# A change to a kernel

A Trainium2 kernel in Tile. Each change is traced through the code before it is run; then its result is given, and at the end why.

## The inputs

The reference program's inputs, by name, type and shape:

~~~text
x: float32 [16, 256, 28, 28]
L0_conv_centroids1: float32 [256, 16, 9]
L0_conv_wsub1: float32 [256, 9, 256]
L0_conv_bn1_gamma: float32 [256]
L0_conv_bn1_beta: float32 [256]
L0_conv_bn1_mean: float32 [256]
L0_conv_bn1_var: float32 [256]
L0_conv_centroids2: float32 [256, 16, 9]
L0_conv_wsub2: float32 [256, 9, 256]
L0_conv_bn2_gamma: float32 [256]
L0_conv_bn2_beta: float32 [256]
L0_conv_bn2_mean: float32 [256]
L0_conv_bn2_var: float32 [256]
L0_conv_se_w1: float32 [256, 16]
L0_conv_se_b1: float32 [16]
L0_conv_se_w2: float32 [16, 256]
L0_conv_se_b2: float32 [256]
~~~

## The kernel

This version passes the check below. Parts that the changes do not touch are left out, as marked.

~~~python
from contextlib import ExitStack
import concourse.bass as bass
import concourse.tile as tile
from concourse import mybir
from concourse.masks import make_block_diagonal
from concourse._compat import with_exitstack
F32 = mybir.dt.float32
I32 = mybir.dt.int32
U32 = mybir.dt.uint32
AF = mybir.ActivationFunctionType
ALU = mybir.AluOpType
AX = mybir.AxisListType
PSUM = bass.MemoryType.PSUM
DRAM = bass.MemoryType.DRAM
P = 128
H = W = 28
HW = H * W
PW = 30
NPAD = PW * PW
RT = 14
N = RT * W
PTW = RT * PW
K = 16
S = 9
NS = 9
NST = 18
GN_EPS = 1e-5
BN_EPS = 1e-5
SHIFT = 75.0
LIM = 1.0e36
CLIM = 64.0
MAPC = 7
HROW = NPAD - 1
NPT = 2
NQ = {"pair": 14, "one": 4}
KO = (8, 4, 5, 6, 7, 0, 1, 2, 3)
BLOCKS = ((0, 0), (0, 1), (1, 1), (1, 0))
SLOTS = {"A11": (0, 0), "A12": (1, 0), "S3": (0, 1), "A22": (1, 1), "S1": None, "S2": None, "S4": None}
PRODUCTS = (
    (5, "A11", 0, KO), (6, "S1", 0, KO[:8]), (7, "S1", 0, KO[8:]), (8, "S3", 1, KO), (9, "S2", 0, KO),
    (10, "S4", 2, KO), (11, "A12", 3, KO), (12, "A22", 0, KO),
)
ROLES = {
    ("lg", 0): (0, 1), ("lg", 1): (2, 3), ("lg", 2): (3, 1), ("lg", 3): (0, 2),
    "nb": 0, ("na", 0): 1, ("na", 1): 2, ("na", 2): 3, ("na", 3): 1, "acc": (2, 3), "small": (1, 2),
}
LAST = {0: (12, 2.05), 1: (8, 2.05), 2: (10, 2.05), 3: (11, 2.9)}
ORDER = (2, 3, 0, 1, 2)
def digits(h):
    g, j = h & 7, h >> 3
    return g >> 1, g & 1, j >> 2, j & 3
def tap_row(s):
    dy, dx = divmod(s, 3)
    return dy + (0, 8, 3)[dx]
BIAS_ROW = 11
def rows_of(m, c, a):
    r, c4, mm = c >> 1, 2 * (c & 1) + a, m & 3
    return r, c4, mm, 16 * r + 4 * mm + c4, 16 * (1 - r) + 4 * mm + c4
# ... lines 59 to 79 left out
):
    nc = tc.nc
    B, C, _ = x.shape
    NB = C // P
    RED = se_w1.shape[1]
    const = ctx.enter_context(tc.tile_pool(name="const", bufs=1))
    dram = ctx.enter_context(tc.tile_pool(name="dram", bufs=1, space=DRAM))
    small = ctx.enter_context(tc.tile_pool(name="small", bufs=2))
    p_ring = ctx.enter_context(tc.tile_pool(name="p_ring", bufs=1, space=PSUM))
    gmat = const.tile([P, P], F32, name="gmat")
# ... lines 90 to 92 left out
    def banks(name, step=None, role=None):
        if step is None:
            spin[0] = (spin[0] + 1) % 4
            tag = spin[0]
        else:
            tag = ((0, 1, 2, 3), (1, 0, 2, 3))[step // 2 % 2][role]
        return p_ring.tile([P, 2, 512], F32, tag=f"ps{tag}", name=name)
    def bank(name, step=None, role=None):
        return banks(name, step, role)[:, 0, :]
    def view(t, off, dims):
        return bass.AP(t.tensor, t.offset + off, [list(d) for d in dims])
    home1 = [dram.tile([C, 2, HROW], F32, name=f"home1_{b}") for b in range(B)]
    home2 = [dram.tile([C, 2, HROW], F32, name=f"home2_{b}") for b in range(B)]
    home1.append(dram.tile([C, 2, HROW], F32, name="home1_x"))
    home2.append(dram.tile([C, 2, HROW], F32, name="home2_x"))
    d_wd = [dram.tile([P, 1024], F32, name=f"d_wd{l}") for l in range(2)]
    d_cwa = dram.tile([P, 1024], F32, name="d_cwa")
    d_cwb = dram.tile([P, 1024], F32, name="d_cwb")
    d_sk = dram.tile([C, S * K], F32, name="d_sk")
    d_ks = dram.tile([C, S * K], F32, name="d_ks")
    d_wa = dram.tile([2 * C, 4 * C], F32, name="d_wa")
    d_wb = dram.tile([C, C], F32, name="d_wb")
    d_ws = {n: dram.tile([P, NS, P], F32, name=f"d_w{n}") for n in ("S1", "S2", "S3", "S4")}
    d_sc = dram.tile([1, C], F32, name="d_sc")
    d_h0 = dram.tile([C, NPAD], F32, name="d_h0")
    nc.scalar.preload_act_table_set("natural_log_exp_and_others")
    io = ctx.enter_context(tc.tile_pool(name="io", bufs=1))
    wpool = ctx.enter_context(tc.tile_pool(name="wpool", bufs=1))
    epool = ctx.enter_context(tc.tile_pool(name="epool", bufs=6))
    rpool = ctx.enter_context(tc.tile_pool(name="rpool", bufs=2))
    xs = {}
    def load_x(b, spare=False):
        if spare:
            t = epool.tile([P, 4, N], F32, tag="e", name="e").rearrange("p i n -> p (i n)")
            t = t.rearrange("p (b n) -> p b n", b=NB)
        else:
            t = io.tile([P, NB, HW], F32, tag="xt", name="xt")
        nc.sync.dma_start(t, x[b].rearrange("(b p) n -> p b n", p=P))
        xs[b] = t
    def load_x0(k):
        if k == 0:
            xs[0] = io.tile([P, NB, HW], F32, tag="xt", name="xt")
        nc.sync.dma_start(xs[0][:, k], x[0, k * P : (k + 1) * P])
    load_x0(0)
    def load(ap, name, eng=None):
        t = const.tile(list(ap.shape), ap.dtype, name=name)
        (eng or nc.sync).dma_start(t, ap)
        return t
    wts = {}
    def load_wd(l, hh, eng=None):
        t = wpool.tile([P, 4, 4, 32], F32, tag=f"wd{hh}", name=f"wd{hh}")
        src = wd1 if l is None else d_wd[l]
        (eng or nc.sync).dma_start(t.rearrange("p a b c -> p (a b c)"), src[:, 512 * hh : 512 * hh + 512])
        wts["wd", hh] = t
    def load_cw(l, hh, eng=None):
        for n, src in (("cwa", cwa1 if l == 0 else d_cwa), ("cwb", cwb1 if l == 0 else d_cwb)):
            t = wpool.tile([P, 4, 4, 32], F32, tag=f"{n}{hh}", name=f"{n}{hh}")
            (eng or nc.sync).dma_start(t.rearrange("p a b c -> p (a b c)"), src[:, 512 * hh : 512 * hh + 512])
            wts[n, hh] = t
    wl = {n: wpool.tile([P, NS, P], F32, name=f"w_{n}") for n in SLOTS}
    def load_w(l, n, eng=None):
        hh, o = SLOTS[n]
        t = wl[n]
        eng = eng or nc.sync
        if l == 0:
            eng.dma_start(t, ws1[:, NS * hh : NS * hh + NS, o * P : (o + 1) * P])
        else:
            eng.dma_start(t[:, 0:8, :], view(d_wa, hh * 8 * P * C + o * P, [[C, P], [P * C, 8], [1, P]]))
            eng.dma_start(t[:, 8, :], d_wb[hh * P : hh * P + P, o * P : (o + 1) * P])
    def load_s(n):
        nc.sync.dma_start(wl[n], d_ws[n])
    def combine(n):
        a, b, op = {
            "S1": ("S3", "A22", ALU.add), "S2": ("S1", "A11", ALU.subtract),
            "S4": ("A12", "S2", ALU.subtract), "S3": ("A11", "S3", ALU.subtract),
        }[n]
        (nc.gpsimd if n in ("S2", "S4") else nc.vector).tensor_tensor(wl[n], wl[a], wl[b], op)
# ... lines 170 to 177 left out
    w1_sb = const.tile([P, NB, 2 * RED], F32, name="w1_sb")
    w2_sb = const.tile([2 * RED, P], F32, name="w2_sb")
    b1_sb = const.tile([2 * RED, 1], F32, name="b1_sb")
    halves = const.tile([2 * RED, NB], F32, name="halves")
# ... lines 182 to 184 left out
    def load_se():
        for k in range(NB):
            nc.sync.dma_start(w1_sb[:, :, k * RED : (k + 1) * RED], se_w1.rearrange("(b p) r -> p b r", p=P))
            nc.sync.dma_start(w2_sb[k * RED : (k + 1) * RED], se_w2[:, k * P : (k + 1) * P])
            nc.sync.dma_start(b1_sb[k * RED : (k + 1) * RED], se_b1.rearrange("(p o) -> p o", o=1))
    m_lo, m_hi, zero = kst[:, 0:1], kst[:, 1:2], kst[:, 2:3]
# ... lines 191 to 195 left out
    pts = [const.tile([P, 8, PTW], F32, name=f"pt{i}") for i in range(NPT)]
    hpads = [io.tile([P, NPAD], F32, tag="pc", name="hpad", bufs=4) for _ in range(NB)]
    xpads = [io.tile([P, NPAD], F32, tag="pc", name="xpad", bufs=4) for _ in range(NB)]
    qs = {
        "pair": [const.tile([P, 2, N], F32, name=f"qp{i}") for i in range(NQ["pair"])],
        "one": [const.tile([P, N], F32, name=f"qo{i}") for i in range(NQ["one"])],
    }
    nc.gpsimd.tensor_scalar(gmat, gmat, 1.0 / 8.0, None, op0=ALU.mult)
    mhalf = const.tile([P, NB], F32, name="mhalf")
# ... lines 205 to 207 left out
    def rsqrt(dst, src, eps, n):
        t = small.tile([P, n], F32, name="rs_t")
        nc.gpsimd.tensor_scalar(t, src, eps, None, op0=ALU.add)
        nc.gpsimd.tensor_tensor(dst, t, mhalf[:, :n], ALU.pow)
    nb2_sb = const.tile([P, NB], F32, name="nb2_sb")
    half_sum = const.tile([P, N], F32, name="half_sum")
    wsum = const.tile([P, 8 * B], F32, name="wsum")
    bn = []
    def setup_bn():
        nc.vector.tensor_scalar_mul(nb2_sb, vecs[:, :, 8], -1.0)
        for l in range(2):
            ga, be, mu, va = (vecs[:, :, 4 * l + i] for i in range(4))
            sc = const.tile([P, NB], F32, name=f"bnsc{l}")
            sh = const.tile([P, NB], F32, name=f"bnsh{l}")
            rsqrt(sc, va, BN_EPS, NB)
            nc.vector.tensor_mul(sc, sc, ga)
            nc.vector.tensor_mul(sh, mu, sc)
            nc.vector.tensor_sub(sh, be, sh)
            bn.append((sc, sh))
    cst = const.tile([P, 64], F32, name="cst")
    def small_bank(name, step):
        return bank(name, step, step and ROLES["small"][step % 2])
    def center_sq(wf, c0, w, eng=None):
        sq = rpool.tile([P, N], F32, tag="r", name="sq")
        (eng or nc.vector).tensor_mul(sq[:, :w], wf[:, c0 : c0 + w], wf[:, c0 : c0 + w])
        return sq
    def center_add(wf, c0, w, sq, step=None):
        ps = small_bank("sqp", step)
        nc.tensor.matmul(ps[:, :w], lhsT=nhalf_sb, rhs=sq[:, :w], start=True, stop=True)
        nc.vector.tensor_add(wf[:, c0 : c0 + w], wf[:, c0 : c0 + w], ps[:, :w])
    def center_mean(wf, n, eng=None):
        g = wf.rearrange("p (g k) -> p g k", k=K)
        nc.vector.tensor_reduce(cst[:, : n // K], g, axis=AX.X, op=ALU.add)
        nc.vector.tensor_scalar_mul(cst[:, : n // K], cst[:, : n // K], 1.0 / K)
        (eng or nc.vector).tensor_sub(g, g, cst[:, : n // K].unsqueeze(2).to_broadcast([P, n // K, K]))
    def center(wf, n):
        for c0 in range(0, n, 256):
            center_add(wf, c0, 256, center_sq(wf, c0, 256))
        center_mean(wf, n)
    def keep_wd(hh):
        nc.gpsimd.dma_start(d_wd[0][:, 512 * hh : 512 * hh + 512], wts["wd", hh].rearrange("p a b c -> p (a b c)"))
    nrm = const.tile([P, B + 1, 3, NB], F32, name="nrm")
    gst = {}
    def gn_stats(b, k):
        if k == 0:
            gst[b] = (
                small.tile([P, NB, 2, 6], F32, name="gn_st"),
                small.tile([P, NB, 2], F32, name="gn_mv"),
            )
        st, mv = gst[b]
        for i in range(2):
            nc.vector.bn_stats(st[:, k, i, :], xs[b][:, k, i * (HW // 2) : (i + 1) * (HW // 2)])
        nc.vector.bn_aggr(mv[:, k, :], st[:, k])
    def gn_mean(b, k0=0, n=NB, step=None):
# ... lines 262 to 266 left out
        gm = small.tile([P, NB, 2], F32, name="gn_gm")
        nc.vector.tensor_copy(gm[:, :n].rearrange("p b t -> p (b t)"), ps)
        dv = small.tile([P, NB], F32, name="gn_dv")
# ... lines 270 to 273 left out
    def gn_var(b, k0=0, n=NB, step=None):
        gm, dv = gst.pop((b, "m"))
        ps = small_bank("gnp", step)[:, :n]
        nc.tensor.matmul(ps, lhsT=gmat, rhs=dv[:, :n], start=True, stop=True)
        var = small.tile([P, NB], F32, name="gn_var")
        nc.vector.tensor_add(var[:, :n], gm[:, :n, 1], ps)
        mean, rstd, shift = (nrm[:, b, i, k0 : k0 + n] for i in range(3))
        nc.vector.tensor_copy(mean, gm[:, :n, 0])
        rsqrt(rstd, var[:, :n], GN_EPS, n)
        nc.gpsimd.tensor_tensor(shift, mean, rstd, ALU.mult)
        nc.gpsimd.tensor_scalar(shift, shift, -1.0, None, op0=ALU.mult)
    def grid(t):
        return t.rearrange("p (r w) -> p r w", w=PW)
    def gn_apply(b, k):
        nc.scalar.activation(
            grid(xpads[k])[:, 1 : H + 1, 1 : W + 1], xs[b][:, k].rearrange("p (r w) -> p r w", w=W), AF.Identity,
            bias=nrm[:, b, 2, k : k + 1], scale=nrm[:, b, 1, k : k + 1],
        )
    def twice(t):
        return view(t, 0, [t.ap[0], [1, 2], [1, HROW]])
    def to_home1(b, k, half=None):
        if k == NB - 1:
            xs.pop(b)
        p0, p1 = (0, P) if half is None else (64 * half, 64 * half + 64)
        nc.sync.dma_start(home1[b][k * P + p0 : k * P + p1], twice(xpads[k][p0:p1]))
    def patches(u, p, single=None):
        hm = (home1 if u["l"] == 0 else home2)[u["b"]]
        at0 = ((u["hh"] * P + 8 * 8 * p) * 2) * HROW + RT * u["t"] * PW
# ... lines 302 to 311 left out
    def logits(u, mm):
        bs = []
        for i in range(4):
            if i % 2 == 0:
                bs.append(banks("lg", u["step"] and u["step"] + mm // 2, ROLES["lg", mm][i // 2]))
            bk = bs[-1][:, i % 2, :]
            for c in range(4):
                nc.tensor.matmul(
# ... lines 320 to 325 left out
    def exps(u, mm):
        eg = epool.tile([P, 4, N], F32, tag="e", name="e")
        for i, bk in enumerate(u.pop(("lg", mm))):
            nc.scalar.activation(eg[:, 2 * i : 2 * i + 2, :], bk[:, :, :N], AF.Exp, scale=2.0)
        u["e", mm] = eg
    def wide_copy(u, mm):
        eg = epool.tile([P, 4, N], F32, tag="e", name="e")
        for i, bk in enumerate(u.pop(("lg", mm))):
            nc.scalar.copy(eg[:, 2 * i : 2 * i + 2, :], bk[:, :, :N])
        u["e", mm] = eg
    def wide_turn(u, mm):
        z = io.tile([P, 4 * N], F32, tag="pb", name="z")
        nc.vector.transpose(z, u["e", mm].rearrange("p i n -> p (i n)"))
        u["z", mm] = z
    def wide_max(u, mm):
        z = u["z", mm]
        mx = small.tile([P, N // 4], F32, name="mx", bufs=1)
        zk = z.rearrange("p (g k) -> p g k", k=K)
        nc.vector.tensor_reduce(mx, zk, axis=AX.X, op=ALU.max)
        u["z", mm] = z, mx
    def wide_sub(u, mm):
        z, mx = u["z", mm]
        zk = z.rearrange("p (g k) -> p g k", k=K)
        nc.gpsimd.tensor_tensor(zk, zk, mx.unsqueeze(2).to_broadcast([P, N // 4, K]), ALU.subtract)
    def wide_back(u, mm):
        z, _ = u.pop(("z", mm))
        nc.vector.transpose(u["e", mm].rearrange("p i n -> p (i n)"), z)
    def wide_exp(u, mm):
        eg = u["e", mm].rearrange("p i n -> p (i n)")
        nc.scalar.activation(eg, eg, AF.Exp, scale=2.0)
    def num_a(u, mm):
        bs = banks("na", u["step"] and u["step"] + 2, ROLES["na", mm])
        es = u["e", mm]
        for i in range(4):
            for r in range(2):
                nc.tensor.matmul(
                    bs[32 * i : 32 * i + 32, r, :N],
                    lhsT=wts["cwa", u["hh"]][64 * r : 64 * r + 64, mm, i, :],
                    rhs=es[64 * r : 64 * r + 64, i, :],
                    start=True, stop=True,
                )
        u["na", mm] = bs
    def num_b(u):
        bs = banks("nb", u["step"] and u["step"] + 2, ROLES["nb"])
        for mm in range(4):
            es = u["e", mm]
            for i in range(4):
                for r in range(2):
                    nc.tensor.matmul(
                        bs[32 * i : 32 * i + 32, r, :N],
                        lhsT=wts["cwb", u["hh"]][64 * r : 64 * r + 64, mm, i, :],
                        rhs=es[64 * r : 64 * r + 64, i, :],
                        start=(mm == 0), stop=(mm == 3),
                    )
        u["nb"] = bs
    def den_b(u):
        b0, b1 = u["nb"][:, 0], u["nb"][:, 1]
        r, w = rpool.tile([P, N], F32, tag="r", name="r"), u["w"]
        nc.vector.tensor_scalar(r, b0[:, :N], m_hi, None, op0=ALU.mult)
        nc.vector.scalar_tensor_tensor(
            r, b1[:, :N], m_lo, r, op0=ALU.mult, op1=ALU.add, accum_out=wsum[:, w : w + 1]
        )
        u["r"] = r
    def split_b(u):
        q = qs["one"][u["qi", 4]]
        nc.scalar.activation(q, u["nb"][:, 0, :N], AF.Identity, bias=zero, scale=m_lo)
        u["q", 8] = q
    def join_b(u):
        q = u["q", 8]
        nc.vector.scalar_tensor_tensor(q, u.pop("nb")[:, 1, :N], m_hi, q, op0=ALU.mult, op1=ALU.add)
    def recip_dve(u):
        nc.vector.reciprocal(u["r"], u["r"])
    def mask_of(k):
        if k == 8:
            return [(xx + 16) % 32 for xx in range(32)]
        mm, r = divmod(k, 2)
        return [16 * (1 - r) + 4 * mm + (xx >> 3) for xx in range(32)]
    def spread(u, mm):
        if mm == 4:
            rb = rpool.tile([P, N], F32, tag="rb1", name="rb1", bufs=1)
            nc.vector.stream_shuffle(rb, u["r"], mask_of(8))
        else:
            rb = rpool.tile([P, 2, N], F32, tag="rb", name="rb", bufs=4)
            for r in range(2):
                nc.vector.stream_shuffle(rb[:, r, :], u["r"], mask_of(2 * mm + r))
        u["rb", mm] = rb
    def pair(u, mm):
        return qs["pair"][u["qi", mm]]
    def scale_q(u, mm):
        q = u["q", 8] if mm == 4 else pair(u, mm)
        nc.gpsimd.tensor_tensor(q, q, u.pop(("rb", mm)), ALU.mult)
    def copy_a(u, mm):
        for r in range(2):
            u["q", 2 * mm + r] = pair(u, mm)[:, r, :]
        nc.scalar.copy(pair(u, mm), u.pop(("na", mm))[:, :, :N])
    def scale_a(u, mm):
        rb = u.pop(("rb", mm))
        for r in range(2):
            u["q", 2 * mm + r] = pair(u, mm)[:, r, :]
        nc.vector.tensor_mul(pair(u, mm), u.pop(("na", mm))[:, :, :N], rb)
    accs = {}
    def product(key, us, w, ks, first=True, last=True, step=None):
        if first:
            accs[key] = bank("acc", step, step and ROLES["acc"][step % 2])
        for n, k in enumerate(ks):
            nc.tensor.matmul(
                accs[key][:, :N], lhsT=wl[w][:, k, :], rhs=us["q", k],
                start=first and n == 0, stop=last and n == len(ks) - 1,
            )
    def mix(out_u, mm, in0, in1):
        if mm == 4:
            nc.gpsimd.tensor_tensor(out_u["q", 8], in0["q", 8], in1["q", 8], ALU.subtract)
        else:
            nc.gpsimd.tensor_tensor(pair(out_u, mm), pair(in0, mm), pair(in1, mm), ALU.subtract)
    ys = {}
    def region(l, b, o, t):
        if l == 0:
            return grid(hpads[o])[:, 1 + RT * t : 1 + RT * t + RT, 1 : W + 1]
        if (b, o) not in ys:
            ys[b, o] = io.tile([P, HW], F32, tag="pc", name="y", bufs=4)
        return ys[b, o][:, N * t : N * t + N]
    def acc_of(l, key):
        a = accs[key][:, :N]
        return a.rearrange("p (r w) -> p r w", w=W) if l == 0 else a
    def half(l):
        return half_sum.rearrange("p (r w) -> p r w", w=W) if l == 0 else half_sum
    def place(l, b, o):
        return half(l) if o is None else region(l, b, *o)
    def acc_copy(l, b, dst, key):
        nc.scalar.copy(place(l, b, dst), acc_of(l, key))
        accs.pop(key)
    def acc_add(l, b, dst, key, other=(), op=ALU.add, pop=True):
        other = place(l, b, dst if other == () else other)
        if op == ALU.add:
            nc.vector.tensor_tensor(place(l, b, dst), acc_of(l, key), other, op)
        else:
            nc.vector.tensor_tensor(place(l, b, dst), other, acc_of(l, key), op)
        if pop:
            accs.pop(key)
    def reg_add(l, b, dst, a0, a1):
        nc.gpsimd.tensor_tensor(place(l, b, dst), place(l, b, a0), place(l, b, a1), ALU.add)
    def norm_out(l, b, o, t, src=None):
# ... lines 468 to 472 left out
        else:
            if (b, "sum") not in ys:
                ys[b, "sum"] = small.tile([P, NB, 2], F32, name="ysum")
# ... lines 476 to 479 left out
    def norm_both(b, o):
        sc, sh = bn[1]
        if o == 0:
            ys[b, "sum"] = small.tile([P, NB, 2], F32, name="ysum")
        nc.scalar.activation(
            ys[b, o], ys[b, o], AF.Identity, bias=sh[:, o : o + 1], scale=sc[:, o : o + 1],
            accum_out=ys[b, "sum"][:, o, 0:1],
        )
    idx = {}
    def to_home2(b, o, r, src=None):
        nc.gpsimd.indirect_dma_start(
            out=home2[b].rearrange("c u n -> (c u) n"),
            out_offset=bass.IndirectOffsetOnAxis(ap=idx["col", o, 5 + r][:, 0:1], axis=0),
            in_=(hpads[o] if src is None else src)[:, r : r + HROW], in_offset=None,
        )
    score = const.tile([P, NB], F32, name="score")
    posn = const.tile([P, NB], F32, name="posn")
    csum = const.tile([P, NB], F32, name="csum")
    def code_load(o):
        c2 = io.tile([P, 1568], F32, tag="pb", name="c2")
        nc.sync.dma_start(c2[:, : S * K], sk2[o * P : (o + 1) * P, :])
        idx["c2"] = c2
    def code_spread(o):
        c2 = idx.pop("c2")
        mean = small.tile([P, S], F32, name="cmean")
# ... lines 505 to 508 left out
        m2 = small.tile([P, 1], F32, name="cm2")
# ... lines 510 to 515 left out
        pk = small.tile([P, K], F32, name="pk")
# ... lines 517 to 520 left out
    def rank_score(o):
        nc.vector.tensor_reduce(score[:, o : o + 1], hpads[o], axis=AX.X, op=ALU.max)
        nc.vector.tensor_scalar_mul(score[:, o : o + 1], score[:, o : o + 1], posn[:, o : o + 1])
        wide = small.tile([P, 32], F32, name="score_w")
        nc.vector.tensor_copy(wide, score[:, o : o + 1].to_broadcast([P, 32]))
        turned = small.tile([P, 32], F32, name="score_t")
        nc.vector.transpose(turned, wide)
        idx["turned", o] = turned
    def rank_keep(o):
        nc.sync.dma_start(view(d_sc, o * P, [[32, 4], [1, 32]]), idx["turned", o][::32, :])
    def h0_keep(o):
        nc.sync.dma_start(d_h0[o * P : (o + 1) * P, :], hpads[o])
    def rank_row():
        row = io.tile([P, 1568], F32, tag="pb", name="row")
        nc.sync.dma_start(row[:, :C], view(d_sc, 0, [[0, P], [1, C]]))
        nc.sync.dma_start(row[:, C : 3 * C], before)
        idx["row"] = row
    def rank_make(o):
        row = idx["row"]
        eq, gt = row[:, 768:1024], (row[:, 1024:1280] if o else row[:, 1280:1536])
        s = score[:, o : o + 1]
        nc.vector.tensor_scalar(eq, row[:, :C], s, None, op0=ALU.is_equal)
        nc.vector.tensor_scalar(gt, row[:, :C], s, None, op0=ALU.is_gt)
        nc.gpsimd.tensor_tensor(eq, eq, row[:, C * (1 + o) : C * (2 + o)], ALU.mult)
        nc.gpsimd.tensor_tensor(gt, gt, eq, ALU.add)
    def rank_sum(o):
        gt = idx["row"][:, 1024:1280] if o else idx["row"][:, 1280:1536]
        rf = small.tile([P, 1], F32, name="rf")
        nc.vector.tensor_reduce(rf, gt, axis=AX.X, op=ALU.add)
        ri = small.tile([P, 1], U32, name="ri", bufs=2)
        nc.vector.tensor_copy(ri, rf)
        idx["rank", o] = ri
    def rank_look(o):
        t = const.tile([P, MAPC], U32, name=f"idx{o}")
        nc.gpsimd.indirect_dma_start(
            out=t, out_offset=None, in_=ids,
            in_offset=bass.IndirectOffsetOnAxis(ap=idx["rank", o][:, 0:1], axis=0),
        )
        idx[o] = t
    def rank_cols(o):
        for col in range(MAPC):
            c = const.tile([P, 1], U32, name=f"col{o}{col}")
            nc.gpsimd.tensor_copy(c, idx[o][:, col : col + 1])
            idx["col", o, col] = c
    def scatter(dst, col, o, src):
        nc.gpsimd.indirect_dma_start(
            out=dst, out_offset=bass.IndirectOffsetOnAxis(ap=idx["col", o, col][:, 0:1], axis=0),
            in_=src, in_offset=None,
        )
    pw = {}
    def stage():
        pw["st"] = io.tile([P, 1568], F32, tag="pb", name="st")
        return pw["st"]
    def h0_load(o):
        nc.sync.dma_start(stage()[:, :NPAD], d_h0[o * P : (o + 1) * P, :])
    def h0_put(o, r):
        to_home2(0, o, r, pw["st"])
    def codes_load(o):
        st = stage()
        nc.sync.dma_start(st[:, : S * K], sk2[o * P : (o + 1) * P, :])
        nc.sync.dma_start(st[:, 256 : 256 + S * K], ks2[o * P : (o + 1) * P, :])
    def codes_put(o, i):
        scatter((d_sk, d_ks)[i], i, o, pw["st"][:, 256 * i : 256 * i + S * K])
    def sub_load(o, part):
        n = 4 * C if part < 2 else C
        nc.sync.dma_start(stage()[:, :n], wsub2[o * P : (o + 1) * P, part * 4 * C : part * 4 * C + n])
    def sub_put(o, part):
        n = 4 * C if part < 2 else C
        scatter(d_wa if part < 2 else d_wb, 2 + part, o, pw["st"][:, :n])
    def prep_wd0():
        st = stage()
        nc.gpsimd.memset(st[:, :512], 0.0)
        for s in range(S):
            nc.sync.dma_start(
                st[tap_row(s) :: 16, :512].rearrange("p (a k) -> p a k", k=K),
                view(d_sk, s * K, [[S * K, 8], [8 * S * K, 32], [1, K]]),
            )
    def prep_wd1():
        st = pw["st"]
        f = st[:, 512:1536].rearrange("p (g a k) -> p g a k", a=2, k=K)
        for a in range(2):
            nc.vector.tensor_scalar(
                f[:, :, a, :], st[:, :512].rearrange("p (g k) -> p g k", k=K),
                m_wd[:, a : a + 1], None, op0=ALU.mult,
            )
    def prep_wd2(part):
        pw["sq"] = center_sq(pw["st"][:, 512:1536], 384 * part, min(384, 1024 - 384 * part), nc.gpsimd)
    def prep_wd3(part, step):
        center_add(pw["st"][:, 512:1536], 384 * part, min(384, 1024 - 384 * part), pw["sq"], step)
    def prep_wd4():
        st = pw.pop("st")
        center_mean(st[:, 512:1536], 1024, nc.gpsimd)
        f = st[:, 512:1536].rearrange("p (g n) -> p g n", n=32)
        nc.gpsimd.tensor_sub(f, f, kbias.unsqueeze(1).to_broadcast([P, 32, 32]))
        nc.sync.dma_start(d_wd[1], st[:, 512:1536])
    def prep_cw0():
        st = stage()
        for g in range(8):
            nc.sync.dma_start(
                st[16 * g : 16 * g + 16, : 32 * S].rearrange("p (g s) -> p g s", s=S),
                view(d_ks, g * 32 * S * K, [[S, K], [S * K, 32], [1, S]]),
            )
    def prep_cwa():
        st = pw["st"]
        src = st[:, : 32 * S].rearrange("p (g s) -> p g s", s=S)
        f = st[:, 512:1536].rearrange("p (g n) -> p g n", n=32)
        for c in range(4):
            nc.vector.tensor_scalar(f[:, :, 8 * c : 8 * c + 8], src[:, :, 0:8], m_cw[:, c : c + 1], None, op0=ALU.mult)
        nc.sync.dma_start(d_cwa, st[:, 512:1536])
    def prep_cwb(part):
        st = pw["st"]
        src = st[:, : 32 * S].rearrange("p (m i s) -> p m i s", i=4, s=S)
        f = st[:, 512:1536].rearrange("p (m i n) -> p m i n", i=4, n=32)
        for m in range(2 * part, 2 * part + 2):
            nc.gpsimd.tensor_copy(f[:, m], m_b[:, m % 4, :].unsqueeze(1).to_broadcast([P, 4, 32]))
            nc.gpsimd.tensor_mul(f[:, m], f[:, m], src[:, m, :, 8:9].to_broadcast([P, 4, 32]))
            nc.gpsimd.tensor_add(f[:, m], f[:, m], ones_b[:, m % 4, :].unsqueeze(1).to_broadcast([P, 4, 32]))
        if part == 3:
            pw.pop("st")
            nc.sync.dma_start(d_cwb, st[:, 512:1536])
# ... lines 641 to 643 left out
        for hh in range(2):
# ... lines 645 to 653 left out
    def sums_put(k0):
        st = pw.pop("st")
        n = min(2, NS - k0)
        f = {w: st[:, 256 * i : 256 * i + P * n] for i, w in enumerate(("A11", "A21", "A12", "A22", "S1"))}
        for dst, a, b, op in (
            ("S1", "A21", "A22", ALU.add), ("A21", "A11", "A21", ALU.subtract),
            ("A22", "S1", "A11", ALU.subtract), ("A12", "A12", "A22", ALU.subtract),
        ):
            nc.gpsimd.tensor_tensor(f[dst], f[a], f[b], op)
        for n0, w in (("S1", "S1"), ("S3", "A21"), ("S2", "A22"), ("S4", "A12")):
            nc.sync.dma_start(d_ws[n0][:, k0 : k0 + n, :], f[w].rearrange("p (s n) -> p s n", n=P))
    se = {}
    def se_hidden(b, step=None):
# ... lines 667 to 674 left out
        hid = small.tile([2 * RED, 1], F32, name="se_hid")
        nc.scalar.activation(hid, ps, AF.Relu, bias=b1_sb, scale=1.0 / HW)
        se[b] = small.tile([2 * RED, NB], F32, name="se_hh")
        nc.scalar.activation(se[b], halves, AF.Copy, scale=hid)
    def se_gate(b, step=None):
        ps = small_bank("sep", step)[:, :NB]
        nc.tensor.matmul(ps, lhsT=w2_sb, rhs=se[b], start=True, stop=True)
        gt = small.tile([P, NB], F32, name="se_gt")
        for k in range(NB):
            nc.scalar.activation(
                gt[:, k : k + 1], ps[:, k : k + 1], AF.Exp, bias=nb2_sb[:, k : k + 1], scale=-1.0
            )
        se[b] = gt
    def se_recip(b):
        nc.vector.tensor_scalar_add(se[b], se[b], 1.0)
        nc.vector.reciprocal(se[b], se[b])
    def finish_gate(b, k):
        y = ys[b, k]
        nc.scalar.activation(y, y, AF.Copy, scale=se[b][:, k : k + 1])
    def finish_norm(b, k):
        if k == 0:
            if b == B - 1:
                ys[b, "t"] = epool.tile([P, 4, N], F32, tag="e", name="xn").rearrange("p i n -> p (i n)")
            else:
                ys[b, "t"] = io.tile([P, 1568], F32, tag="pb", name="xn")
        nc.scalar.activation(
            ys[b, "t"][:, HW * k : HW * k + HW], xs[b][:, k], AF.Identity,
            bias=nrm[:, b, 2, k : k + 1], scale=nrm[:, b, 1, k : k + 1],
        )
    def finish_sum(b, k):
        nc.gpsimd.tensor_tensor(ys[b, k], ys[b, k], ys[b, "t"][:, HW * k : HW * k + HW], ALU.add)
        if k == NB - 1:
            ys.pop((b, "t"))
    def finish_relu(b, k):
        nc.scalar.activation(ys[b, k], ys[b, k], AF.Relu)
    def finish_add(b, k):
        nc.gpsimd.tensor_tensor(ys[b, k], ys[b, k], xs[b][:, k], ALU.add)
    def finish_fast(b, k):
        y = ys[b, k]
        t = ys[b, "t"][:, HW * k : HW * k + HW]
        nc.vector.scalar_tensor_tensor(y, y, se[b][:, k : k + 1], t, op0=ALU.mult, op1=ALU.add)
        if k == NB - 1:
            ys.pop((b, "t"))
        nc.vector.scalar_tensor_tensor(y, y, 0.0, xs[b][:, k], op0=ALU.max, op1=ALU.add)
    def store(b, k, dst=None, eng=None):
        (eng or nc.sync).dma_start(out[b, k * P : (k + 1) * P, :] if dst is None else dst, ys.pop((b, k)))
        if k == NB - 1:
            se.pop(b)
            xs.pop(b)
            ys.pop((b, "sum"))
    fl = const.tile([P, 4], F32, name="fl")
    fi = const.tile([1, 1], I32, name="fi")
    def flags():
        ok = epool.tile([P, 4, N], F32, tag="e", name="ok").rearrange("p i n -> p (i n)")
        ok = ok[:, : 16 * B].rearrange("p (a n) -> p a n", a=2)
        nc.vector.tensor_scalar(ok[:, 0], wsum, LIM, None, op0=ALU.is_le)
        nc.vector.tensor_scalar(ok[:, 1], wsum, 0.0, None, op0=ALU.is_ge)
        nc.vector.tensor_reduce(fl[:, 0:1], ok.rearrange("p a n -> p (a n)"), axis=AX.X, op=ALU.min)
        nc.vector.tensor_scalar(fl[:, 0:1], fl[:, 0:1], -1.0, 1.0, op0=ALU.mult, op1=ALU.add)
        nc.vector.tensor_reduce(fl[:, 2:3], csum, axis=AX.X, op=ALU.max)
        nc.vector.tensor_scalar(fl[:, 2:3], fl[:, 2:3], CLIM, None, op0=ALU.is_gt)
        nc.vector.tensor_add(fl[:, 0:1], fl[:, 0:1], fl[:, 2:3])
        nc.vector.memset(fl[:, 3:4], 1.0)
    def flag_sum():
        ps = bank("flp")[:, :1]
        nc.tensor.matmul(ps[0:1], lhsT=fl[:, 3:4], rhs=fl[:, 0:1], start=True, stop=True)
        nc.vector.tensor_copy(fi, ps[0:1])
    jobs = {}
    def at(cl, sub, f, *a, **kw):
        jobs.setdefault((cl, sub), []).append((f, a, kw))
    blocks = []
    for l in range(2):
        for b in range(B):
            for r, (hh, t) in enumerate(BLOCKS):
                blocks.append({"l": l, "b": b, "t": t, "hh": hh, "r": r, "step": 2 * len(blocks)})
    homes = []
    for j, u in enumerate(blocks):
        gi, g = 8 * (j // 4), 2 * j
        for mm in range(5):
            kind = "one" if mm == 4 else "pair"
            homes.append(((g + 2, 2.1) if 2 <= mm < 4 else (g + 2, 1.2), 1, j, mm, kind))
            homes.append(((gi + LAST[u["r"]][0], LAST[u["r"]][1] + 0.01 * ORDER[mm]), 0, j, mm, kind))
    free = {kind: list(range(n)) for kind, n in NQ.items()}
    for _, alloc, j, mm, kind in sorted(homes):
        if alloc:
            blocks[j]["qi", mm] = free[kind].pop(0)
        else:
            free[kind].append(blocks[j]["qi", mm])
    for j, u in enumerate(blocks):
        g = 2 * j
        u["w"] = j
        wide = u["l"] == 1 and u["hh"] == 0
        for p in range(2):
            u["pt", p] = pts[p]
            at(g + p - NPT, 0.5, patches, u, p, nc.gpsimd if 0 < g + p < 5 else None)
            for q in range(2):
                mm = 2 * p + q
                at(g + p, 0.1 + 0.1 * q, logits, u, mm)
                if wide and mm == 0:
                    at(g, 0.12, wide_copy, u, mm)
                    at(g, 0.9, wide_turn, u, mm)
                    at(g + 1, 0.03, wide_max, u, mm)
                    at(g + 1, 0.03, wide_sub, u, mm)
                    at(g + 1, 0.06, wide_back, u, mm)
                    at(g + 1, 0.9, wide_exp, u, mm)
                else:
                    at(g + p, 0.12 + 0.1 * q, exps, u, mm)
        copied = (0, 1)
        at(g + 2, 1.2, num_b, u)
        for mm in range(4):
            at(g + 2, 1.25 + 0.02 * mm, num_a, u, mm)
            if mm in copied:
                at(g + 2, 1.26 + 0.02 * mm, copy_a, u, mm)
        at(g + 2, 1.4, den_b, u)
        at(g + 2, 1.45, split_b, u)
        at(g + 2, 1.5, recip_dve, u)
        for mm in (2, 3):
            if mm not in copied:
                at(g + 2, 2.1 + 0.02 * mm, spread, u, mm)
                at(g + 2, 2.1 + 0.02 * mm, scale_a, u, mm)
        at(g + 2, 2.3, join_b, u)
        for mm in (4, *copied):
            at(g + 3, 0.04, spread, u, mm)
            at(g + 3, 0.04, scale_q, u, mm)
    for l in range(2):
        for b in range(B):
            n = l * B + b
            g = 8 * n
            us = blocks[4 * n : 4 * n + 4]
            for c, w, r, ks in PRODUCTS:
                at(g + c, 2.0, product, (n, c), us[r], w, ks, step=g + c)
            for mm in (4, 2, 3, 0, 1):
                at(g + 5, 2.5, mix, us[0], mm, us[1], us[0])
                at(*((g + 6, 2.2) if 2 <= mm < 4 else (g + 7, 1.75)), mix, us[1], mm, us[2], us[1])
                at(*((g + 7, 2.6) if n < B - 1 else (g + 8, 1.0)), mix, us[0], mm, us[2], us[0])
                at(g + 10, 1.0, mix, us[0], mm, us[0], us[3])
            c11, c12, c21, c22 = (0, 0), (0, 1), (1, 0), (1, 1)
            at(g + 6, 0.0, acc_copy, l, b, c11, (n, 5))
            at(g + 7, 0.0, acc_copy, l, b, None, (n, 6))
            at(g + 8, 0.0, acc_add, l, b, None, (n, 7))
            at(g + 9, 0.0, acc_add, l, b, c21, (n, 8), c11)
            at(g + 10, 0.0, acc_add, l, b, c22, (n, 9), c11, pop=False)
            at(g + 10, 0.01, acc_add, l, b, c21, (n, 9))
            at(g + 10, 0.05, reg_add, l, b, c12, c22, None)
            at(g + 10, 0.06, reg_add, l, b, c22, c21, None)
            at(g + 11, 0.0, acc_add, l, b, c12, (n, 10))
            at(g + 12, 0.0, acc_add, l, b, c11, (n, 11))
            at(g + 13, 0.0, acc_add, l, b, c21, (n, 12), op=ALU.subtract)
            if l == 0 or b == B - 1:
                at(g + 11, 1.9, norm_out, l, b, *c12)
                at(g + 11, 1.91, norm_out, l, b, *c22)
                at(g + 12, 1.46, norm_out, l, b, *c11)
                at(g + 13, 0.3, norm_out, l, b, *c21)
            else:
                for o in range(NB):
                    at(g + 12 + o, 0.3 if o else 1.46, norm_both, b, o)
            if l == 0:
                for o in range(2):
                    if b == 0:
                        at(g + 13, 0.35, rank_score, o)
                        at(g + 13, 0.6, rank_keep, o)
                        at(g + 12 + 2 * o, 0.65 if o else 1.93, h0_keep, o)
                    else:
                        for r in range(2):
                            at(g + 12 + o + (o and r), (1.72, 2.3)[r] if o == 0 else (1.805, 2.9)[r], to_home2, b, o, r)
                if b + 1 < B:
                    at(*((g - 1, 2.6) if b else (2, 1.65)), load_x, b + 1)
                    for q in range(NB):
                        at(g + (1 + q if b else 3), 0.3, gn_stats, b + 1, q)
                    at(g + 3, 2.1, gn_mean, b + 1, step=g + 3)
                    at(g + 4, 2.4, gn_var, b + 1, step=g + 4)
                    for q in range(NB):
                        at(g + 5, 0.9 if b else 0.3, gn_apply, b + 1, q)
                        at(g + 5, 1.9 if b or q else 0.9, to_home1, b + 1, q)
            else:
                last = b == B - 1
                at(*((g + 11, 0.6) if last else (g + 13, 2.6)), load_x, b, last)
                at(g + 13, 2.1, se_hidden, b, g + 13)
                at(*((g + 14, 1.05, se_gate, b, g + 14) if last else (g + 16, 2.4, se_gate, b, g + 16)))
                at(*((g + 14, 1.05) if last else (g + 17, 0.02)), se_recip, b)
                for q in range(NB):
                    at(*((g + 12, 0.4) if last else (g + 19, 0.9)), finish_norm, b, q)
                    if not last:
                        at(g + 18, 1.9, finish_gate, b, q)
                        at(g + 20, 0.05, finish_sum, b, q)
# ... lines 860 to 865 left out
                if b == B - 1:
                    at(g + 11, 0.65, flags)
# ... lines 868 to 874 left out
    for hh in range(2):
# ... lines 876 to 880 left out
    for o in range(2):
        at(15, 1.9, rank_make, o)
        at(17, 0.3, rank_sum, o)
        at(17, 1.805, rank_look, o)
# ... lines 885 to 922 left out
    def norm0(k):
        gn_stats(0, k)
        gn_mean(0, k, 1)
        gn_var(0, k, 1)
        gn_apply(0, k)
    def center_wd(hh):
        center(wts["wd", hh].rearrange("p a b c -> p (a b c)"), 512)
# ... lines 930 to 946 left out
    with tc.If(rv > 0):
        with tc.For_i(0, B, 1) as it:
            t = io.tile([P, NB, HW], F32, tag="xt", name="xt")
            nc.gpsimd.dma_start(t, x[bass.ds(it, 1)].rearrange("o (b p) n -> p (o b) n", p=P))
            xs[B] = t
            hpads[:] = [io.tile([P, NPAD], F32, tag="pc", name="hpad", bufs=4) for _ in range(NB)]
            xpads[:] = [io.tile([P, NPAD], F32, tag="pc", name="xpad", bufs=4) for _ in range(NB)]
# ... lines 954 to 962 left out
            for l in range(2):
# ... lines 964 to 969 left out
                for t2 in range(2):
                    us = []
                    for hh in range(2):
# ... lines 973 to 976 left out
                        for mm in range(4):
# ... lines 978 to 982 left out
                            wide_turn(u, mm)
                            wide_max(u, mm)
                            wide_sub(u, mm)
                            wide_back(u, mm)
                            wide_exp(u, mm)
                        num_b(u)
                        den_b(u)
                        split_b(u)
                        join_b(u)
                        recip_dve(u)
                        spread(u, 4)
                        scale_q(u, 4)
                        for mm in range(4):
                            spread(u, mm)
                            num_a(u, mm)
                            scale_a(u, mm)
                    for o in range(2):
# ... lines 1000 to 1016 left out
_NAMES = ("L0_conv_centroids", "L0_conv_wsub")
# ... lines 1018 to 1030 left out
    before = np.zeros((P, 2, ch), np.float32)
    for c0 in range(ch):
        i, a, m, c = digits(c0)
        r, c4, mm, rn, rs = rows_of(m, c, a)
        hh = m >> 2
# ... lines 1036 to 1076 left out
def kernel(**inputs):
# ... lines 1078 to 1083 left out
    args = [nc.dram_tensor(n, a.shape, _mybir.dt.from_np(a.dtype), kind="ExternalInput").ap() for n, a in arrays.items()]
    flat = arrays["in_x"].shape
    args.append(nc.dram_tensor("out_0_dram", flat, _mybir.dt.float32, kind="ExternalOutput").ap())
# ... lines 1087 to 1091 left out
~~~

## The check

Each version is built for the chip and then run in the instruction-level simulator with its race detector on. The run must end, and the outputs must be finite and agree with the reference within bounds. A version can fail by a data race, a semaphore race, a deadlock, NaN or inf, wrong values, a read of memory that it has not written, or a refusal by the build. The simulator fills memory that was never written with NaN and refuses most reads of bytes that still belong to an earlier tile. Tile gives a tile its slot at its first write; tiles of one tag take their slots in the order in which the code first writes them, while other ready work may be reordered; a deadlock over slots is found when the kernel is built.

## Change 1, to the kernel above

~~~diff
--- before.py
+++ after.py
@@ -32,8 +32,9 @@
 MAPC = 7
 HROW = NPAD - 1
 NPT = 2
-NQ = {"pair": 14, "one": 4}
-KO = (8, 4, 5, 6, 7, 0, 1, 2, 3)
+NQ = {"pair": 12, "one": 4}
+KO = (2, 3, 4, 5, 6, 7, 8, 0, 1)
+SLOT_MM = (1, 2, 3, 0)
 BLOCKS = ((0, 0), (0, 1), (1, 1), (1, 0))
 SLOTS = {"A11": (0, 0), "A12": (1, 0), "S3": (0, 1), "A22": (1, 1), "S1": None, "S2": None, "S4": None}
 PRODUCTS = (
@@ -41,11 +42,11 @@
     (10, "S4", 2, KO), (11, "A12", 3, KO), (12, "A22", 0, KO),
 )
 ROLES = {
-    ("lg", 0): (0, 1), ("lg", 1): (2, 3), ("lg", 2): (3, 1), ("lg", 3): (0, 2),
-    "nb": 0, ("na", 0): 1, ("na", 1): 2, ("na", 2): 3, ("na", 3): 1, "acc": (2, 3), "small": (1, 2),
+    ("lg", 0): (0, 1), "nb": 2, ("lg", 1): (3, 0), ("lg", 2): (2, 3), "na": (0, 1, 2, 3), ("lg", 3): (0, 1),
+    "acc": (1, 2), "small": (0, 1),
 }
 LAST = {0: (12, 2.05), 1: (8, 2.05), 2: (10, 2.05), 3: (11, 2.9)}
-ORDER = (2, 3, 0, 1, 2)
+ORDER = (4, 0, 1, 2, 3)
 def digits(h):
     g, j = h & 7, h >> 3
     return g >> 1, g & 1, j >> 2, j & 3
@@ -95,7 +96,7 @@
             spin[0] = (spin[0] + 1) % 4
             tag = spin[0]
         else:
-            tag = ((0, 1, 2, 3), (1, 0, 2, 3))[step // 2 % 2][role]
+            tag = (role - step // 2) % 4
         return p_ring.tile([P, 2, 512], F32, tag=f"ps{tag}", name=name)
     def bank(name, step=None, role=None):
         return banks(name, step, role)[:, 0, :]
@@ -118,7 +119,7 @@
     nc.scalar.preload_act_table_set("natural_log_exp_and_others")
     io = ctx.enter_context(tc.tile_pool(name="io", bufs=1))
     wpool = ctx.enter_context(tc.tile_pool(name="wpool", bufs=1))
-    epool = ctx.enter_context(tc.tile_pool(name="epool", bufs=6))
+    epool = ctx.enter_context(tc.tile_pool(name="epool", bufs=7))
     rpool = ctx.enter_context(tc.tile_pool(name="rpool", bufs=2))
     xs = {}
     def load_x(b, spare=False):
@@ -354,7 +355,7 @@
         eg = u["e", mm].rearrange("p i n -> p (i n)")
         nc.scalar.activation(eg, eg, AF.Exp, scale=2.0)
     def num_a(u, mm):
-        bs = banks("na", u["step"] and u["step"] + 2, ROLES["na", mm])
+        bs = banks("na", u["step"] and u["step"] + 2, ROLES["na"][SLOT_MM.index(mm)])
         es = u["e", mm]
         for i in range(4):
             for r in range(2):
@@ -378,19 +379,19 @@
                         start=(mm == 0), stop=(mm == 3),
                     )
         u["nb"] = bs
-    def den_b(u):
-        b0, b1 = u["nb"][:, 0], u["nb"][:, 1]
-        r, w = rpool.tile([P, N], F32, tag="r", name="r"), u["w"]
-        nc.vector.tensor_scalar(r, b0[:, :N], m_hi, None, op0=ALU.mult)
+    def split_r(u):
+        u["r"] = rpool.tile([P, N], F32, tag="r", name="r")
+        nc.scalar.activation(u["r"], u["nb"][:, 0, :N], AF.Identity, bias=zero, scale=m_hi)
+    def join_r(u):
+        r, w = u["r"], u["w"]
         nc.vector.scalar_tensor_tensor(
-            r, b1[:, :N], m_lo, r, op0=ALU.mult, op1=ALU.add, accum_out=wsum[:, w : w + 1]
+            r, u["nb"][:, 1, :N], m_lo, r, op0=ALU.mult, op1=ALU.add, accum_out=wsum[:, w : w + 1]
         )
-        u["r"] = r
-    def split_b(u):
+    def split_q(u):
         q = qs["one"][u["qi", 4]]
         nc.scalar.activation(q, u["nb"][:, 0, :N], AF.Identity, bias=zero, scale=m_lo)
         u["q", 8] = q
-    def join_b(u):
+    def join_q(u):
         q = u["q", 8]
         nc.vector.scalar_tensor_tensor(q, u.pop("nb")[:, 1, :N], m_hi, q, op0=ALU.mult, op1=ALU.add)
     def recip_dve(u):
@@ -742,6 +743,8 @@
     jobs = {}
     def at(cl, sub, f, *a, **kw):
         jobs.setdefault((cl, sub), []).append((f, a, kw))
+    def wide_next(j):
+        return j + 1 < len(blocks) and blocks[j + 1]["l"] == 1 and blocks[j + 1]["hh"] == 0
     blocks = []
     for l in range(2):
         for b in range(B):
@@ -752,7 +755,7 @@
         gi, g = 8 * (j // 4), 2 * j
         for mm in range(5):
             kind = "one" if mm == 4 else "pair"
-            homes.append(((g + 2, 2.1) if 2 <= mm < 4 else (g + 2, 1.2), 1, j, mm, kind))
+            homes.append(((g + 2, 1.0) if mm == 4 else (g + 3, 1.0), 1, j, mm, kind))
             homes.append(((gi + LAST[u["r"]][0], LAST[u["r"]][1] + 0.01 * ORDER[mm]), 0, j, mm, kind))
     free = {kind: list(range(n)) for kind, n in NQ.items()}
     for _, alloc, j, mm, kind in sorted(homes):
@@ -766,50 +769,51 @@
         wide = u["l"] == 1 and u["hh"] == 0
         for p in range(2):
             u["pt", p] = pts[p]
-            at(g + p - NPT, 0.5, patches, u, p, nc.gpsimd if 0 < g + p < 5 else None)
+            at(g + p - NPT, 1.5, patches, u, p, nc.gpsimd if 0 < g + p < 5 else None)
             for q in range(2):
                 mm = 2 * p + q
-                at(g + p, 0.1 + 0.1 * q, logits, u, mm)
+                at(g + p, 0.1 + q, logits, u, mm)
                 if wide and mm == 0:
                     at(g, 0.12, wide_copy, u, mm)
                     at(g, 0.9, wide_turn, u, mm)
-                    at(g + 1, 0.03, wide_max, u, mm)
-                    at(g + 1, 0.03, wide_sub, u, mm)
-                    at(g + 1, 0.06, wide_back, u, mm)
-                    at(g + 1, 0.9, wide_exp, u, mm)
+                    at(g, 1.38, wide_max, u, mm)
+                    at(g, 1.39, wide_sub, u, mm)
+                    at(g + 1, 1.22, wide_back, u, mm)
+                    at(g + 1, 1.95, wide_exp, u, mm)
                 else:
-                    at(g + p, 0.12 + 0.1 * q, exps, u, mm)
-        copied = (0, 1)
-        at(g + 2, 1.2, num_b, u)
-        for mm in range(4):
-            at(g + 2, 1.25 + 0.02 * mm, num_a, u, mm)
-            if mm in copied:
-                at(g + 2, 1.26 + 0.02 * mm, copy_a, u, mm)
-        at(g + 2, 1.4, den_b, u)
-        at(g + 2, 1.45, split_b, u)
-        at(g + 2, 1.5, recip_dve, u)
-        for mm in (2, 3):
-            if mm not in copied:
-                at(g + 2, 2.1 + 0.02 * mm, spread, u, mm)
-                at(g + 2, 2.1 + 0.02 * mm, scale_a, u, mm)
-        at(g + 2, 2.3, join_b, u)
-        for mm in (4, *copied):
-            at(g + 3, 0.04, spread, u, mm)
-            at(g + 3, 0.04, scale_q, u, mm)
+                    at(g + p, 0.12 + q, exps, u, mm)
+        kept = SLOT_MM[2 if wide_next(j) else 3 :]
+        at(g + 2, 1.0, num_b, u)
+        at(g + 2, 1.05, split_r, u)
+        at(g + 2, 1.2, join_r, u)
+        at(g + 2, 1.25, recip_dve, u)
+        at(g + 2, 1.3, split_q, u)
+        at(g + 2, 1.35, join_q, u)
+        for i, mm in enumerate(SLOT_MM):
+            at(g + 3, 1.0 + 0.01 * i, num_a, u, mm)
+            if mm in kept:
+                at(g + 3, 1.05, copy_a, u, mm)
+            else:
+                at(g + 2, 1.4 + 0.01 * i, spread, u, mm)
+                at(g + 3, 1.04 + 0.001 * i, scale_a, u, mm)
+        for mm in (4, *kept):
+            at(g + 3, 1.2, spread, u, mm)
+            at(g + 3, 1.3, scale_q, u, mm)
     for l in range(2):
         for b in range(B):
             n = l * B + b
             g = 8 * n
             us = blocks[4 * n : 4 * n + 4]
             for c, w, r, ks in PRODUCTS:
-                at(g + c, 2.0, product, (n, c), us[r], w, ks, step=g + c)
-            for mm in (4, 2, 3, 0, 1):
+                step = g + c - (c == 5 and n == 0)
+                at(step, 2.0, product, (n, c), us[r], w, ks, step=step)
+            for mm in (1, 2, 3, 4, 0):
                 at(g + 5, 2.5, mix, us[0], mm, us[1], us[0])
-                at(*((g + 6, 2.2) if 2 <= mm < 4 else (g + 7, 1.75)), mix, us[1], mm, us[2], us[1])
-                at(*((g + 7, 2.6) if n < B - 1 else (g + 8, 1.0)), mix, us[0], mm, us[2], us[0])
-                at(g + 10, 1.0, mix, us[0], mm, us[0], us[3])
+                at(g + 7, 1.35 if mm in (4, 0) else 1.25, mix, us[1], mm, us[2], us[1])
+                at(g + 8, 1.4, mix, us[0], mm, us[2], us[0])
+                at(g + 10, 1.4, mix, us[0], mm, us[0], us[3])
             c11, c12, c21, c22 = (0, 0), (0, 1), (1, 0), (1, 1)
-            at(g + 6, 0.0, acc_copy, l, b, c11, (n, 5))
+            at(g + 6 - (n == 0), 0.0, acc_copy, l, b, c11, (n, 5))
             at(g + 7, 0.0, acc_copy, l, b, None, (n, 6))
             at(g + 8, 0.0, acc_add, l, b, None, (n, 7))
             at(g + 9, 0.0, acc_add, l, b, c21, (n, 8), c11)
@@ -823,37 +827,37 @@
             if l == 0 or b == B - 1:
                 at(g + 11, 1.9, norm_out, l, b, *c12)
                 at(g + 11, 1.91, norm_out, l, b, *c22)
-                at(g + 12, 1.46, norm_out, l, b, *c11)
+                at(g + 12, 1.9, norm_out, l, b, *c11)
                 at(g + 13, 0.3, norm_out, l, b, *c21)
             else:
                 for o in range(NB):
-                    at(g + 12 + o, 0.3 if o else 1.46, norm_both, b, o)
+                    at(g + 12 + o, 0.3 if o else 1.9, norm_both, b, o)
             if l == 0:
                 for o in range(2):
                     if b == 0:
-                        at(g + 13, 0.35, rank_score, o)
-                        at(g + 13, 0.6, rank_keep, o)
+                        at(g + 13, 1.9, rank_score, o)
+                        at(g + 13, 1.91, rank_keep, o)
                         at(g + 12 + 2 * o, 0.65 if o else 1.93, h0_keep, o)
                     else:
                         for r in range(2):
-                            at(g + 12 + o + (o and r), (1.72, 2.3)[r] if o == 0 else (1.805, 2.9)[r], to_home2, b, o, r)
+                            at(g + 12 + o + (o and r), (1.95, 1.96)[r] if o == 0 else (1.805, 2.9)[r], to_home2, b, o, r)
                 if b + 1 < B:
                     at(*((g - 1, 2.6) if b else (2, 1.65)), load_x, b + 1)
                     for q in range(NB):
-                        at(g + (1 + q if b else 3), 0.3, gn_stats, b + 1, q)
+                        at(*((g + 1 + q, 0.3 if q else 1.9) if b else (3, 1.9)), gn_stats, b + 1, q)
                     at(g + 3, 2.1, gn_mean, b + 1, step=g + 3)
-                    at(g + 4, 2.4, gn_var, b + 1, step=g + 4)
+                    at(g + 4, 2.1, gn_var, b + 1, step=g + 4)
                     for q in range(NB):
-                        at(g + 5, 0.9 if b else 0.3, gn_apply, b + 1, q)
-                        at(g + 5, 1.9 if b or q else 0.9, to_home1, b + 1, q)
+                        at(g + 5, 1.9, gn_apply, b + 1, q)
+                        at(g + 5, 1.92, to_home1, b + 1, q)
             else:
                 last = b == B - 1
                 at(*((g + 11, 0.6) if last else (g + 13, 2.6)), load_x, b, last)
                 at(g + 13, 2.1, se_hidden, b, g + 13)
-                at(*((g + 14, 1.05, se_gate, b, g + 14) if last else (g + 16, 2.4, se_gate, b, g + 16)))
-                at(*((g + 14, 1.05) if last else (g + 17, 0.02)), se_recip, b)
+                at(*((g + 14, 1.05, se_gate, b, g + 14) if last else (g + 14, 2.4, se_gate, b, g + 14)))
+                at(*((g + 14, 1.05) if last else (g + 15, 1.9)), se_recip, b)
                 for q in range(NB):
-                    at(*((g + 12, 0.4) if last else (g + 19, 0.9)), finish_norm, b, q)
+                    at(*((g + 12, 0.4) if last else (g + 19, 1.9)), finish_norm, b, q)
                     if not last:
                         at(g + 18, 1.9, finish_gate, b, q)
                         at(g + 20, 0.05, finish_sum, b, q)
@@ -864,7 +868,7 @@
                         at(g + 14, 1.92, finish_fast, b, q)
                         at(g + 14, 1.92, store, b, q)
                 if b == B - 1:
-                    at(g + 11, 0.65, flags)
+                    at(g + 11, 1.9, flags)
                     at(g + 12, 2.9, flag_sum)
     at(1, 1.65, load_w, 0, "A11")
     at(3, 1.65, load_w, 0, "S3")
@@ -880,8 +884,8 @@
     at(14, 0.7, rank_row)
     for o in range(2):
         at(15, 1.9, rank_make, o)
-        at(17, 0.3, rank_sum, o)
-        at(17, 1.805, rank_look, o)
+        at(17, 1.9, rank_sum, o)
+        at(17, 1.95, rank_look, o)
     for o in range(2):
         at(18 + o, 2.7, rank_cols, o)
         at(20 + 2 * o, 0.6, h0_load, o)
@@ -986,9 +990,10 @@
                             wide_back(u, mm)
                             wide_exp(u, mm)
                         num_b(u)
-                        den_b(u)
-                        split_b(u)
-                        join_b(u)
+                        split_r(u)
+                        join_r(u)
+                        split_q(u)
+                        join_q(u)
                         recip_dve(u)
                         spread(u, 4)
                         scale_q(u, 4)
~~~

### Trace

1. Hunks in diff order.
   - Constants: `NQ["pair"]` 14 to 12, new `KO`, new `SLOT_MM`. These touch the `qp` tiles and product tap order.
   - `ROLES`, `ORDER`: PSUM tags `ps0..ps3`, and the order of freed homes.
   - `banks`: tag is now `(role - step // 2) % 4`.
   - `epool` bufs 6 to 7.
   - `num_a`: role by `SLOT_MM.index(mm)`.
   - `den_b/split_b/join_b` become `split_r/join_r/split_q/join_q`.
   - `homes`: new allocation times.
   - Block schedule: patches, logits, wide chain, numerators, spreads.
   - Products and mixes: (0,5) one step earlier, mixes moved.
   - Norms, ranks, home writes, GroupNorm, gate, flags: times moved.
   - Fallback branch: new call names.

2. Space. N = 392. Two fewer `[P,2,N]` tiles save 2 x 3136 = 6272 bytes. One more `[P,4,N]` tile adds 6272. The net is 0.

3. Does `free["pair"].pop(0)` run dry at 12? Allocation is at (8n+2r+3, 1.0), four each. Frees are at 8n+12, 8n+8, 8n+10 and (8n+11, 2.9) for r = 0..3.
   - At 8n+3: old r0, old r3 and new r0 make 12.
   - At 8n+7: r0, r1, r2 make 12.
   - At 8n+9: r0, r2, r3 make 12, since r1 went at 8n+8.
   - It fits exactly.
   - "one": at (8n+8, 1.0) r0..r3 make 4; at (8n+2, 1.0) old r0, r2, r3 and new r0 make 4; at 8n+4 there are 3. It fits.
   - First writes (`split_q` 1.3, `scale_a` 1.04) follow allocation. Last reads (products at 2.0) precede the frees at 2.05.

4. Do mixes read finished operands? `kept` is (3,0) when the next block is wide, else (0,). Wide means l = 1 and hh = 0, that is r0 and r1.
   - The dangerous reader is `at(g + 7, 1.35 if mm in (4, 0) else 1.25, mix, us[1], ...)`, because `scale_q` of a kept mm comes at 1.3. If mm 3 of us[2] were kept, 1.25 would read it unscaled.
   - us[2] is followed by r3 with hh = 1, so `wide_next` is false and kept is (0,). mm 1, 2, 3 come from `scale_a` at 1.04. mm 4 and 0 are mixed at 1.35. Closed.
   - g+5, 2.5 reads us[1], finished at (g+5, 1.3).
   - g+8, 1.4 follows product 7 and precedes product 9.
   - g+10, 1.4 reads us[3], finished at g+9. The products see the same operands as before.
   - Product (0,5) at step 4 reads us[0], finished at (3, 1.3), and A11, loaded at (1, 1.65). `acc_copy` is at (5, 0.0).

5. PSUM tags over one regular pair of steps. Role r has the tag of the preceding phase's role r-1.
   - Even step: lg0 on roles 0,1, consumed at 0.12. nb on role 2 at 1.0, read until `join_q` at 1.35. lg1 on 3,0 at 1.1: role 3 was the odd-step acc, consumed at 0.0. acc on role 1, small on role 0.
   - Odd step: acc read at 0.0. lg2 on 2,3: nb and lg1 are consumed. `num_a` on 0..3 at 1.00 to 1.03: all earlier tenants are consumed. lg3 on 0,1 at 1.1 follows `scale_a` of mm 1 and 2 at 1.04 and 1.041, never kept. acc on role 2, small on role 1.
   - No tenant is asked to leave before its reader is emitted. A double-read acc (n,9) is read at g+10, 0.0 and 0.01, before lg1.

6. Does block 0 break this? `u["step"] and u["step"] + 2` gives 0 for step 0, so its numerators use phase 0 tags while running in phase 1.
   - `num_b` takes tag 2 at (2, 1.0). Block 1's lg1 in phase 1 has role 3 at tag 2, first written at (2, 1.1), before `join_q` at (2, 1.35). So lg1 waits for a release by later code.
   - Is there a cycle? The release needs `split_r`, `join_r`, `split_q`, `join_q`. They read nb, masks, r and q, and none reads lg1 or its exponentials. `exps` at 1.12 is not ready while lg1 waits, so the ready `split_q` may be scheduled on ScalarE ahead of it. It is a stall, not a cycle.
   - `num_a` of block 0 at (3, 1.0) takes tags 0,1,2,3. lg2 (tags 1,2) and lg1 (tags 2,3) are consumed. lg3 takes tags 3,0 at 1.1, after `copy_a` of mm 0 at 1.05 and `scale_a` of mm 1. No cycle.

7. The `e` ring. Block j holds four tiles until `num_a` at (g+3, 1.0 to 1.03). The next block writes its tiles at g+2, 0.12; g+2, 1.12; g+3, 0.12, making 7. The eighth at g+3, 1.12 follows the four last reads. The tail users (`load_x` spare at g+11, `xn`, `ok`) come after the last block's numerators at g+9.

8. `r`, `rb`, `rb1`. r lives from (g+2, 1.05) to (g+3, 1.2), with two slots. rb: at most 3 at g+2, popped at 1.04, then at most 2 more. rb1 is written at 1.2 and read at 1.3. Spreads at g+2, 1.4 follow `recip_dve` at 1.25.

9. `split_r` is legal: ScalarE reads PSUM and writes SBUF, with `[P,1]` scale and bias. `join_r` has one PSUM tensor input, which matters because the Trainium skill says VectorE reads a second PSUM input as zeros. ScalarE reads bank half 0 and VectorE half 1, different banks. The arithmetic equals `den_b`; `wsum` is still written before `flags`.

10. Single slot `pb`. z now lives from (g, 0.9) to (g+1, 1.22). `finish_norm` comes at g+19 = 8(n+2)+3, sub 1.9, after the second wide block's `wide_back` at 1.22, and ends at g+20, 0.05. `row` lives from (14, 0.7) to (17, 1.9), before `h0_load` at 20. The stages in the left-out schedule are not visible. One that follows z would only wait for `wide_back`, which needs only `wide_sub`. `wide_exp` at (g+1, 1.95) precedes `num_b` at (g+2, 1.0).

11. `pts`: the previous block's last read is at 1.1 of step g+p-2. Patches write at 1.5. home1[b+1] is written at (g+5, 1.92), read from (g+6, 1.5). Closed.

12. Layer ends. `norm_out` c11 at g+12, 1.9 precedes `h0_keep` 1.93 and `to_home2` 1.95. `rank_score` reads hpads[0] at (13, 1.9); b = 1 overwrites it at (14, 0.0). `rank_keep` 1.91 precedes `rank_row` (14, 0.7). `rank_sum` 1.9 precedes `rank_look` 1.95. `se_gate` at g+14 follows `se_hidden` at g+13; `se_recip` g+15 precedes `finish_gate` g+18.

13. Later reads of shared weights: logits of mm 3 now read `wd` at 1.1 instead of 0.2, and `num_a` reads `cwa` at g+3 instead of g+2. Reloads for layer 1 sit in left-out lines. The gap for hh = 1 is from 8B-1 to 8B+4 for wd and from 8B+1 to 8B+6 for cw, so room exists, but their keys are not shown.

14. Fallback: `split_r, join_r, split_q, join_q` read nb before the pop, then `recip_dve`, then `spread`. Step None makes `banks` ignore the roles.

15. Weighing. No printed line gives a fault. The riskiest new access is block 1's lg1 on tag 2 while block 0's nb is unread; it closes because `join_q` and its inputs need nothing from lg1. The next is the us[1] mix at 1.25, closed by `wide_next` being false for r = 2. What remains is the unseen reload times. The forecast is a pass.

Verdict before the run: it passes the check (chance of passing: 75 in 100).

### Result

The version deadlocked.

~~~text
DeadlockException: Deadlock detected!
Tile lg_467 (needed by I-468, InstMatmult from kernel.py::320) is waiting for a slot of tag 'ps2' of pool 'p_ring' (bufs=1); all of that tag's slots are held by nb_432.
If the tiles on a line above must be live at the same time, raise bufs= for their tag or give some of them another tag.
  line 1092, in kernel: with _tile.TileContext(nc) as tc:
~~~

## Trying a fix

Step 6 names this wait but wrongly calls it a stall: nb_432 is block 0's `nb`, lg_467 block 1's `lg1`, both `ps2`. `u["step"] and` leaves 0 unshifted. A repair must make block 0's step nonzero with its phase unchanged; the `blocks` line mends `num_b`, `num_a` and `logits` together.

~~~diff
--- before.py
+++ after.py
@@ -750,5 +750,5 @@
         for b in range(B):
             for r, (hh, t) in enumerate(BLOCKS):
-                blocks.append({"l": l, "b": b, "t": t, "hh": hh, "r": r, "step": 2 * len(blocks)})
+                blocks.append({"l": l, "b": b, "t": t, "hh": hh, "r": r, "step": 2 * len(blocks) + 8})
     homes = []
     for j, u in enumerate(blocks):
~~~

Adding 8 moves `step // 2` by 4, so every later block keeps its tags. Block 0's `nb` now takes role 2 of phase 1, `ps1`, while block 1's `lg1` takes `ps2` and `ps3`. No space changes. The remaining risks are an unseen reader of `u["step"]`, a left-out `pb` stage meeting the longer life of `z`, and the moved weight reads against unseen reloads. The printed schedule favours a pass. Chance of passing: 73 in 100.

The patched version passed the check.

The run confirms that the deadlock is gone once block 0's `num_b` and `num_a` take phase 1 tags; it tests neither alone, and the patched version was not run on a chip. The patch cures the fault for the check and gives up no printed overlap. The cause counts `logits` among the calls it mends, but 0 and 1 both give `step // 2` = 0, so block 0's `lg` tags were right before it. Nor must a repair make block 0's step nonzero: by the printed code, testing `u["step"] is not None` in `num_b` and `num_a` gives block 0 the same tags. The forecast's doubts rested on left-out lines.

## Why change 1 failed

The deciding rule comes from the message: a tag with `bufs=1` has one slot, and a new tile gets it only after the last reader of its holder. `join_r` (1.2), `split_q` (1.3) and `join_q` (1.35) were still to read `nb` when `logits` asked at 1.1.

The kernel before the change had the same `and`, but its `join_b` at (2, 2.3) stood before the next printed request for that tag, at (3, 0.1).

Neither the message nor the printed code shows which edge keeps those readers back. Likely `exps` of the new `lg` (1.12) stands before `split_q` on ScalarE.

On a chip. The build stops while the instructions are being ordered, so no program exists and nothing reaches a chip.

The trace in hindsight. Step 6 went wrong. It found the exact pair, "So lg1 waits for a release by later code", then closed it with "It is a stall, not a cycle". That assumed, without a supporting line, that ScalarE and VectorE work written after the waiting `logits` would be ordered ahead of it to free the slot. The check says that other ready work may be reordered; it does not promise that it will rescue a single-slot tag.

Step 5's own test, "No tenant is asked to leave before its reader is emitted", fails for block 0. Step 15 ranked this as the riskiest access but closed it with the same unsupported argument, so its "No printed line gives a fault" was wrong too.

Step 6's other half holds on recount: block 0's `num_a` tiles on tags 0 to 3 are all read by 1.05, before `lg` for mm 3 at 1.1. The regular rotation in step 5 also holds.

To carry over. When a change picks single-slot tags by a step number, compute the tags for step 0 through any `step and step + n`, and treat as a likely deadlock a tile requested in code order before the last reader of the tile holding its slot, if an edge may keep that reader back behind work that waits for the new tile.
